# A change to a kernel

A Trainium2 kernel in raw Bass. Each change is traced through the code before it is run; then its result is given, and at the end why.

## The inputs

From the reference program:

~~~python
kernel_name = 'mk_flamingo_gated_d1_seqx_r4_05d586'
~~~

The reference program's inputs, by name, type and shape:

~~~text
x: float32 [16, 128, 256]
ctx_1024: float32 [16, 128, 256]
fside_BxS2_0: float32 [16, 128]
itok_BxS2_0_7: int32 [16, 128]
mask_BxS2_bf0: bool [16, 128]
g_xattn: float32 [1]
g_ffn: float32 [1]
L0_xattn_Wq: float32 [256, 256]
L0_xattn_Wk_b: float32 [8, 256, 256]
L0_xattn_Wv_b: float32 [8, 256, 256]
L0_xattn_Wo: float32 [256, 256]
L0_xattn_bo: float32 [256]
L0_ffn_w_router: float32 [256]
L0_ffn_W_qkv: float32 [768, 256]
L0_ffn_W_out: float32 [256, 256]
L0_ffn_g1: float32 [256]
L0_ffn_g2: float32 [256]
L0_ffn_W1: float32 [682, 256]
L0_ffn_W2: float32 [682, 256]
L0_ffn_W3: float32 [256, 682]
~~~

## The kernel

This version passes the check below. Parts that the changes do not touch are left out, as marked.

~~~python
import numpy as np
import concourse.bass as bass
from concourse import mybir
from contextlib import ExitStack
F32 = mybir.dt.float32
BF16 = mybir.dt.bfloat16
I32 = mybir.dt.int32
U32 = mybir.dt.uint32
U8 = mybir.dt.uint8
ALU = mybir.AluOpType
ACT = mybir.ActivationFunctionType
AX = mybir.AxisListType
P = 128
B = 16
D = 256
KC = D // P
H = 16
HD = D // H
G = 4
C = H // G
SLOT = P // G
E = 8
NTILE = B + E
DFF = 682
FC = 6
DFFP = FC * P
NEG = -float(2 ** 100)
SCALE = 1.0 / float(HD) ** 0.5
LN_EPS = 1e-5
RMS_EPS = 1e-6
# ... lines 31 to 36 stand in the diff
    with stack:
        def sb(name, shape, dt=F32):
            return stack.enter_context(nc.sbuf_tensor(name, shape, dt))
        def pair(name, shape, dt=F32):
            return [sb(f"{name}{s}", shape, dt) for s in range(NS)]
        def sem(name):
            return stack.enter_context(nc.semaphore(name))
        def sems(name, n=NS):
            return [sem(f"{name}{s}") for s in range(n)]
# ... lines 46 to 55 left out
        dve_held = sb("dve_held", [1, 1])
# ... lines 57 to 61 left out
        scan_keep = sb("scan_keep", [P, E, B])
        ones_e = sb("ones_e", [P, E])
# ... lines 64 to 75 stand in the diff
        w3_pad = sb("w3_pad", [P, FC, D])
        g1_col = sb("g1_col", [P, KC])
        g2_col = sb("g2_col", [P, KC])
# ... lines 79 to 100 left out
        expert_f = sb("expert_f", [1, NTILE])
        expert_i = sb("expert_i", [1, NTILE], I32)
        table_zero = sb("table_zero", [NTILE, P])
# ... lines 104 to 118 stand in the diff
        pow_in = pair("pow_in", [P, 2])
        pow_out = pair("pow_out", [P, 2])
        any_open = pair("any_open", [P, 1])
# ... lines 122 to 127 left out
        xn_t = pair("xn_t", [P, KC, P])
        q_t = pair("q_t", [P, C, P])
        k_t = pair("k_t", [P, C, P])
        q_aug = pair("q_aug", [P, C, P])
# ... lines 132 to 139 stand in the diff
        score = pair("score", [P, 1])
        score_wide = pair("score_wide", [P, P])
        h = pair("h", [P, D])
        h_t = pair("h_t", [P, KC, P])
        x2 = pair("x2", [P, D])
        h2 = pair("h2", [P, D])
        h2_t = pair("h2_t", [P, KC, P])
        probs_flat = [t[:, :, :, :].rearrange("p g c m -> p (g c m)") for t in probs]
# ... lines 148 to 153 stand in the diff
        def bank(s, g):
            return banks[4 * s + g]
        bucket_loaded = sem("bucket_loaded")
        small_loaded = sem("small_loaded")
        rows_loaded = sem("rows_loaded")
        weights_loaded = sem("weights_loaded")
        wkv_loaded = sem("wkv_loaded")
        pool_const = sem("pool_const")
        pool_step = sem("pool_step")
        pool_carried = sem("pool_carried")
        consts_ready = sem("consts_ready")
# ... lines 165 to 178 left out
        ctx_gathered = sems("ctx_gathered", UN)
        ctx_turned = sems("ctx_turned", UN)
        ctx_t_ready = sems("ctx_t_ready", UN)
        kv_in_psum = sems("kv_in_psum", UN)
        kv_copied = sems("kv_copied", UN)
        kv_stored = sems("kv_stored", UN)
# ... lines 185 to 188 left out
        v1_ready = sems("v1_ready")
        v2_ready = sems("v2_ready")
        x_bias_ready = sems("x_bias_ready")
        dve_step = sems("dve_step")
# ... lines 193 to 195 left out
        xn_ready = sems("xn_ready")
        xn_in_psum = sems("xn_in_psum")
        xn_t_ready = sems("xn_t_ready")
        q_in_psum = sems("q_in_psum")
        k_in_psum = sems("k_in_psum")
# ... lines 201 to 205 left out
        max_in_psum = sems("max_in_psum")
        q_aug_ready = sems("q_aug_ready")
# ... lines 208 to 216 stand in the diff
        h_ready = sems("h_ready")
        h_in_psum = sems("h_in_psum")
        h_t_ready = sems("h_t_ready")
        h2_ready = sems("h2_ready")
# ... lines 221 to 227 left out
        out_ready = sems("out_ready")
        out_stored = sems("out_stored")
        block = stack.enter_context(nc.Block())
        @block.sync
        def _(sp):
            sp.dma_start(bucket_i[:, :], bucket_t).then_inc(bucket_loaded, 16)
            sp.dma_start(wkv_sb[:, :, :, :].rearrange("p a e n -> p (a e n)"), wkv).then_inc(wkv_loaded, 16)
            sp.wait_ge(table_filled, 16 * B)
            sp.dma_start(table_rows[:, :], token_of_slot.rearrange("(t m) o -> t (m o)", m=P)).then_inc(table_loaded, 16)
            def load_x(s, it):
                sp.dma_start(x_sb[s][:, :], x[bass.ds(NS * it + s, 1), :, :].rearrange("a p d -> (a p) d")
# ... lines 239 to 261 stand in the diff
                sp.wait_ge(kv_stored[j], 16 * (NTILE // UN))
        @block.gpsimd
        def _(pool):
# ... lines 265 to 288 left out
            for g in range(G):
                ins = pool.affine_select(out=minus_one_rows[:, :], in_=minus_one_rows[:, :], compare_op=ALU.not_equal,
# ... lines 291 to 298 left out
            pool.tensor_copy(ident_b[:, :], ident[:, :]).then_inc(consts_ready, 1)
            pool.wait_ge(consts_ready, 1)
            pool.wait_ge(table_zeroed, 16)
            pool.wait_ge(slots_ready, 1)
            for b in range(B):
                pool.indirect_dma_start(out=token_of_slot, out_offset=bass.IndirectOffsetOnAxis(ap=slot_u[:, b:b + 1], axis=0),
# ... lines 305 to 332 stand in the diff
                carry(NTILE + NS * it + s)
                pool.indirect_dma_start(out=kv_raw[s][:, :], out_offset=None, in_=kv_sorted,
                                        in_offset=bass.IndirectOffsetOnAxis(ap=kv_index[s][:, 0:1], axis=0)
                                        ).then_inc(kv_gathered[s], 16)
            def spread_kv(s, it):
                pool.tensor_copy(k_pad[s][:, :, 0:HD], kv_raw[s][:, 0:D].rearrange("p (h d) -> p h d", h=H)
                                 ).then_inc(k_pad_ready[s], 1)
                pool.tensor_copy(v1[s][:, :, 0:HD], kv_raw[s][:, D:2 * D].rearrange("p (h d) -> p h d", h=H)
# ... lines 341 to 377 stand in the diff
            act.dma_start(gates_raw[:, 1:2], g_f.rearrange("(a n) -> a n", a=1).to_broadcast([P, 1])).then_inc(small_loaded, 16)
            act.dma_start(g1_col[:, :], g1).then_inc(small_loaded, 16)
# ... lines 380 to 382 left out
            act.dma_start(router_row[:, :], w_router.rearrange("(a n) -> a n", a=1).to_broadcast([P, D])).then_inc(small_loaded, 16)
            act.dma_start(bias_row[:, :], bo.rearrange("(a n) -> a n", a=1).to_broadcast([P, D])).then_inc(small_loaded, 16)
# ... lines 385 to 405 stand in the diff
                act.wait_ge(xn_in_psum[s], it + 1)
                act.activation(xn_t[s][:, :, :], three(bank(s, 0)[:, 0:D]), ACT.Copy).then_inc(xn_t_ready[s], 1)
            def copy_qk(s, u):
                act.wait_ge(q_in_psum[s], u + 1)
                act.activation(q_t[s][:, :, :], bank(s, 1)[:, :].rearrange("p (c m) -> p c m", c=C),
                               ACT.Copy).then_inc(q_t_ready[s], 1)
                act.wait_ge(k_in_psum[s], u + 1)
                act.activation(k_t[s][:, :, :], bank(s, 2)[:, :].rearrange("p (c m) -> p c m", c=C),
                               ACT.Identity, bias=minus_one_rows[:, 0:1]).then_inc(k_t_ready[s], 1)
            def copy_v(s, it):
                act.wait_ge(v_in_psum[s], it + 1)
                act.activation(v2[s][:, :, 0:HD], bank(s, 3)[:, 0:D].rearrange("p (h d) -> p h d", h=H),
                               ACT.Copy).then_inc(v2_ready[s], 1)
            def exponentials(s, u):
                act.wait_ge(scores_t_ready[s], u + 1)
# ... lines 421 to 429 stand in the diff
            def copy_h2(s, it):
                act.wait_ge(h2_in_psum[s], it + 1)
                act.activation(h2_t[s][:, :, :], three(bank(s, 0)[:, 0:D]), ACT.Copy).then_inc(h2_t_ready[s], 1)
            def tanh_half(s, it):
                act.wait_ge(ff_a_ready[s], it + 1)
# ... lines 435 to 462 stand in the diff
            pe.wait_ge(onehot_ready, 1)
            pe.matmul(banks[6][:, 0:P], before_b[:, :], onehot_b[:, :, :], start=True, stop=True)
            pe.matmul(banks[7][:, 0:P], ones_b[:, :], onehot_b[:, :, :], start=True, stop=True).then_inc(counts_ready, 1)
            pe.wait_ge(table_loaded, 16)
            pe.transpose(banks[5][:, 0:NTILE], table_rows[:, :], ident[0:NTILE, 0:NTILE]).then_inc(table_turned, 1)
            def turn(dst, src):
                for k in range(KC):
                    ins = pe.transpose(dst[:, k * P:(k + 1) * P], src[:, k * P:(k + 1) * P], ident[:, :])
                return ins
            def turn_tile(j, i):
                pe.wait_ge(ctx_gathered[j], 16 * i + 16)
                turn(banks[j % 2], tile_ctx[j]).then_inc(ctx_turned[j], 1)
# ... lines 475 to 481 stand in the diff
                                    start=(k == 0), stop=(k == KC - 1))
                ins.then_inc(kv_in_psum[j], 1)
# ... lines 484 to 490 stand in the diff
                        if j + 1 >= 2:
# ... lines 492 to 497 stand in the diff
            def project_pad(dst, w, act_t):
                for c in range(C):
                    for k in range(KC):
                        ins = pe.matmul(dst[:, c * P:(c + 1) * P], w[:, k, c * P:(c + 1) * P], act_t[:, k, :],
# ... lines 502 to 514 stand in the diff
                return m[:, :].unsqueeze(1).to_broadcast([P, C, P])
            def scores(s, u):
# ... lines 517 to 522 left out
                for c in range(C):
                    for g in range(G):
                        ins = pe.matmul(bank(s, g)[:, c * P:(c + 1) * P], head(q_t[s], c, g), head(k_t[s], c, g),
                                        start=False, stop=(c == C - 1), skip_group_check=True)
                ins.then_inc(scores_ready[s], 1)
            def turn_max(s, u):
                pe.wait_ge(max_ready[s], u + 1)
                for c in range(C):
                    ins = pe.transpose(bank(s, 0)[:, c * P:(c + 1) * P],
                                       max_pad[s][:, c, :, :].rearrange("p g w -> p (g w)"), ident[:, :])
                ins.then_inc(max_in_psum[s], 1)
            def scores_turned(s, u):
# ... lines 535 to 539 left out
                for c in range(C):
                    for g in range(G):
# ... lines 542 to 563 stand in the diff
                pe.transpose(bank(s, 0)[:, 0:P], score_wide[s][:, :], ident[:, :]).then_inc(score_in_psum[s], 1)
            def turn_h(s, it):
                pe.wait_ge(h_ready[s], it + 1)
                turn(bank(s, 3), h[s]).then_inc(h_in_psum[s], 1)
            def qkv_layer2(s, it):
                pe.wait_ge(h_t_ready[s], it + 1)
                project_pad(bank(s, 1), wq2_pad, h_t[s]).then_inc(q_in_psum[s], 1)
                project_pad(bank(s, 2), wk2_pad, h_t[s]).then_inc(k_in_psum[s], 1)
                for k in range(KC):
                    ins = pe.matmul(bank(s, 3)[:, 0:D], h_t[s][:, k, :], wv2[:, k, :], start=(k == 0), stop=(k == KC - 1))
                ins.then_inc(v_in_psum[s], 1)
            def turn_h2(s, it):
                pe.wait_ge(h2_ready[s], it + 1)
                turn(bank(s, 0), h2[s]).then_inc(h2_in_psum[s], 1)
            def ff_place(s, n, first, second):
                return (bank(s, first)[:, n * P:(n + 1) * P] if n < 4 else bank(s, second)[:, (n - 4) * P:(n - 3) * P])
            def ff_up(s, it):
                pe.wait_ge(h2_t_ready[s], it + 1)
                for w, first, second, done in ((w1_pad, 1, 2, ff_a_ready), (w2_pad, 3, 0, ff_b_ready)):
                    for n in range(FC):
                        for k in range(KC):
                            ins = pe.matmul(ff_place(s, n, first, second), w[:, k, n * P:(n + 1) * P], h2_t[s][:, k, :],
                                            start=(k == 0), stop=(k == KC - 1))
                    ins.then_inc(done[s], 1)
# ... lines 588 to 636 stand in the diff
                ins = dve.tensor_scalar(onehot[:, e, :], bucket_i[:, :], float(e), None, ALU.is_equal)
            ins.then_inc(route, 1)
            dve.wait_ge(route, 1)
            dve.tensor_copy(onehot_b[:, :, :], onehot[:, :, :]).then_inc(onehot_ready, 1)
            dve.wait_ge(consts_ready, 1)
            dve.wait_ge(counts_ready, 1)
            flat = "p e b -> p (e b)"
            dve.tensor_tensor_scan(totals_scan[:, :, :].rearrange(flat), scan_keep[:, :, :].rearrange(flat),
                                   banks[7][:, 0:P], 0.0, ALU.mult, ALU.add).then_inc(route, 1)
# ... lines 646 to 668 left out
            dve.tensor_reduce(slot_f[:, :], rank[:, :, :].rearrange("p e b -> p b e"), AX.X, ALU.add).then_inc(route, 1)
            dve.wait_ge(route, 13)
            dve.tensor_copy(slot_u[:, :], slot_f[:, :]).then_inc(slots_ready, 1)
            for t in (wq_pad, wq2_pad, wk2_pad):
                dve.memset(t[:, :, :], 0.0)
            for t in (w1_pad, w2_pad):
# ... lines 675 to 681 stand in the diff
            def heads(t):
                return t.rearrange("p (h d) -> p h d", h=H)
            for k in range(KC):
# ... lines 685 to 692 left out
            dve.tensor_scalar(open_cols[:, :], pad_cols[:, :], -NEG, NEG, ALU.mult, ALU.add)
            dve.wait_ge(gates_ready, 1)
            dve.tensor_scalar(bias_row[:, :], bias_row[:, :], gates[:, 0:1], None, ALU.mult).then_inc(weights_ready, 1)
# ... lines 696 to 716 stand in the diff
                dve.memset(dve_held[:, :], 0.0)
                step(s, dve.bn_aggr(mean_var[s][:, :], stats[s][:, :]))
# ... lines 719 to 721 left out
                dve.scalar_tensor_tensor(pow_in[s][:, 1:2], pow_in[s][:, 0:1], RMS_EPS, mean_var[s][:, 1:2],
                                         ALU.mult, ALU.add).then_inc(pow_asked[s], 1)
# ... lines 724 to 741 left out
            def maxima(s, u):
                dve.wait_ge(scores_ready[s], u + 1)
                for g in range(G):
                    ins = dve.tensor_reduce(max_pad[s][:, :, g, HD], bank(s, g)[:, :].rearrange("p (c m) -> p c m", c=C),
                                            AX.X, ALU.max)
                ins.then_inc(max_ready[s], 1)
            def join_max(s, u):
                dve.wait_ge(max_in_psum[s], u + 1)
                dve.tensor_tensor(q_aug[s][:, :, :], bank(s, 0)[:, :].rearrange("p (c m) -> p c m", c=C), q_t[s][:, :, :],
# ... lines 751 to 767 stand in the diff
                                          ALU.subtract, ALU.mult))
                dve.tensor_scalar(h[s][:, :], x1[s][:, :], mean_var[s][:, 0:1], pow_out[s][:, 1:2],
                                  ALU.subtract, ALU.mult).then_inc(h_ready[s], 1)
# ... lines 771 to 774 left out
                dve.tensor_copy(score_wide[s][:, :], score[s][:, 0:1].to_broadcast([P, P])).then_inc(score_ready[s], 1)
            def rank_masks(s, it):
# ... lines 777 to 787 left out
            def residual2(s, it):
                dve.wait_ge(mixed_ready[s], 2 * it + 2)
                step(s, dve.tensor_tensor(x2[s][:, :], bank(s, 2)[:, 0:D], y[s][:, :], ALU.add))
                last_step(s)
                step(s, dve.tensor_tensor_reduce(junk[s][:, :], x2[s][:, :], x2[s][:, :], 1.0 / D, 0.0, ALU.mult,
                                                 ALU.add, score[s][:, 0:1]))
                last_step(s)
                dve.tensor_scalar(pow_in[s][:, :], score[s][:, 0:1].to_broadcast([P, 2]), RMS_EPS, None, ALU.add
                                  ).then_inc(pow_asked[s], 1)
            def normalise_x2(s, it):
                dve.wait_ge(pow_ready[s], 3 * it + 3)
                dve.tensor_scalar(h2[s][:, :], x2[s][:, :], pow_out[s][:, 0:1], None, ALU.mult).then_inc(h2_ready[s], 1)
            def swiglu(s, it):
                dve.wait_ge(tanh_ready[s], it + 1)
                dve.scalar_tensor_tensor(silu_a[s][:, 0:512], tanh_a[s][:, 0:512], 1.0, bank(s, 1)[:, :], ALU.add, ALU.mult)
                step(s, dve.scalar_tensor_tensor(silu_a[s][:, 512:DFFP], tanh_a[s][:, 512:DFFP], 1.0,
                                                 bank(s, 2)[:, 0:DFFP - 512], ALU.add, ALU.mult))
                dve.wait_ge(ff_b_ready[s], it + 1)
                last_step(s)
                dve.scalar_tensor_tensor(hidden[s][:, 0:512], bank(s, 3)[:, :], 0.5, silu_a[s][:, 0:512], ALU.mult, ALU.mult)
                dve.scalar_tensor_tensor(hidden[s][:, 512:DFFP], bank(s, 0)[:, 0:DFFP - 512], 0.5, silu_a[s][:, 512:DFFP],
# ... lines 809 to 856 stand in the diff
           L0_xattn_Wv_b, L0_xattn_Wo, L0_xattn_bo, L0_ffn_w_router, L0_ffn_W_qkv, L0_ffn_W_out, L0_ffn_g1,
           L0_ffn_g2, L0_ffn_W1, L0_ffn_W2, L0_ffn_W3):
# ... lines 859 to 883 left out
~~~

## The check

Each version is built for the chip and then run in the instruction-level simulator with its race detector on. The run must end, and the outputs must be finite and agree with the reference within bounds. A version can fail by a data race, a semaphore race, a deadlock, NaN or inf, wrong values, a read of memory that it has not written, or a refusal by the build. The simulator fills memory that was never written with NaN and refuses most reads of bytes that still belong to an earlier tile.

## Change 1, to the kernel above

~~~diff
--- before.py
+++ after.py
@@ -31,6 +31,13 @@
 NS = 2
 NB = B // NS
 UN = 4
+def at_least(eng, sem, n):
+    if not (isinstance(n, int) and n == 0):
+        eng.wait_ge(sem, n)
+def turns(eng, n, body):
+    body(0)
+    with eng.Fori(1, n) as i:
+        body(i)
 def build(nc, x, ctx_in, times, times_t, bucket_t, pad, pad_t, g_x, g_f, wq, wkv, wo, bo,
           w_router, wqkv_t, wout_t, g1, g2, w1t, w2t, w3t, out):
     stack = ExitStack()
@@ -64,12 +71,12 @@
         wkv_sb = sb("wkv_sb", [P, KC, E, 2 * D])
         raw_q = sb("raw_q", [P, KC, D])
         wq_pad = sb("wq_pad", [P, KC, H * SLOT])
-        wo_sb = sb("wo_sb", [P, KC, D])
+        wo_pad = sb("wo_pad", [P, C, D])
         raw_qkv = sb("raw_qkv", [P, KC, 3 * D])
         wq2_pad = sb("wq2_pad", [P, KC, H * SLOT])
         wk2_pad = sb("wk2_pad", [P, KC, H * SLOT])
         wv2 = sb("wv2", [P, KC, D])
-        wout_sb = sb("wout_sb", [P, KC, D])
+        wout_pad = sb("wout_pad", [P, C, D])
         raw_ff = sb("raw_ff", [P, 2, KC, DFF])
         w1_pad = sb("w1_pad", [P, KC, DFFP])
         w2_pad = sb("w2_pad", [P, KC, DFFP])
@@ -104,15 +111,12 @@
         table_rows = sb("table_rows", [NTILE, P])
         table_cols = sb("table_cols", [P, NTILE], U32)
         tile_index = sb("tile_index", [P, UN], U32)
-        tile_ctx = [sb(f"tile_ctx{j}", [P, D]) for j in range(UN)]
-        tile_ctx_t = [sb(f"tile_ctx_t{j}", [P, KC, P]) for j in range(2)]
-        tile_kv = [sb(f"tile_kv{j}", [P, 2 * D]) for j in range(UN)]
         x_sb = pair("x_sb", [P, D])
         kv_index = pair("kv_index", [P, 1], U32)
         kv_raw = pair("kv_raw", [P, 2 * D])
         k_pad = pair("k_pad", [P, H, SLOT])
-        v1 = pair("v1", [P, H, HD + 1])
-        v2 = pair("v2", [P, H, HD + 1])
+        v1 = pair("v1", [P, H, SLOT])
+        v2 = pair("v2", [P, H, SLOT])
         x_bias = pair("x_bias", [P, D])
         stats = pair("stats", [P, 6])
         mean_var = pair("mean_var", [P, 2])
@@ -132,8 +136,9 @@
         max_pad = pair("max_pad", [P, C, G, SLOT])
         probs = pair("probs", [P, G, C, P])
         denom = pair("denom", [P, H])
-        attn = pair("attn", [P, D])
-        attn_t = pair("attn_t", [P, KC, P])
+        mixed_blocks = pair("mixed_blocks", [P, H, SLOT])
+        attn_blocks = pair("attn_blocks", [P, H, SLOT])
+        attn_t = pair("attn_t", [P, C, P])
         x1 = pair("x1", [P, D])
         y = pair("y", [P, D])
         junk = pair("junk", [P, D])
@@ -148,6 +153,10 @@
         tanh_a = [t[:, 0:DFFP] for t in probs_flat]
         silu_a = tanh_a
         hidden = [t[:, DFFP:2 * DFFP] for t in probs_flat]
+        tile_kv = [probs_flat[0][:, j * 2 * D:(j + 1) * 2 * D] for j in range(UN)]
+        tile_ctx = [probs_flat[1][:, j * D:(j + 1) * D] for j in range(UN)]
+        tile_ctx_t = [probs_flat[1][:, (UN + j) * D:(UN + j + 1) * D].rearrange("p (k m) -> p k m", k=KC)
+                      for j in range(2)]
         x3 = pair("x3", [P, D])
         y_out = pair("y_out", [P, D])
         banks = [stack.enter_context(nc.psum_tensor(f"bank{i}", [P, 512], F32)) for i in range(8)]
@@ -208,9 +217,8 @@
         scores_t_ready = sems("scores_t_ready")
         probs_ready = sems("probs_ready")
         pv_ready = sems("pv_ready")
-        attn_ready = sems("attn_ready")
-        attn_in_psum = sems("attn_in_psum")
         attn_t_ready = sems("attn_t_ready")
+        x1_ready = sems("x1_ready")
         mixed_ready = sems("mixed_ready")
         score_ready = sems("score_ready")
         score_in_psum = sems("score_in_psum")
@@ -239,23 +247,28 @@
                              ).then_inc(x_loaded[s], 16)
             for s in range(NS):
                 load_x(s, 0)
-            with sp.Fori(0, NTILE // UN) as i:
+            def store_tiles(i):
                 for j in range(UN):
                     sp.wait_ge(kv_copied[j], i + 1)
                     sp.dma_start(kv_sorted[bass.ds((UN * i + j) * P, P), :], tile_kv[j][:, :]).then_inc(kv_stored[j], 16)
-            def next_loads_and_store(it, more):
+            turns(sp, NTILE // UN, store_tiles)
+            def half(it, s, has_x, has_z, more):
+                if has_z:
+                    sp.wait_ge(out_ready[s], it)
+                    sp.dma_start(out[bass.ds(NS * (it - 1) + s, 1), :, :].rearrange("a p d -> (a p) d"), y_out[s][:, :]
+                                 ).then_inc(out_stored[s], 16)
+                if has_x and more:
+                    sp.wait_ge(x_bias_ready[s], it + 1)
+                    sp.wait_ge(xn_ready[s], it + 1)
+                    load_x(s, it + 1)
+            def rows(it, first=False, last=False, more=True):
                 for s in range(NS):
-                    if more:
-                        sp.wait_ge(x_bias_ready[s], it + 1)
-                        sp.wait_ge(xn_ready[s], it + 1)
-                        load_x(s, it + 1)
-                for s in range(NS):
-                    sp.wait_ge(out_ready[s], it + 1)
-                    sp.dma_start(out[bass.ds(NS * it + s, 1), :, :].rearrange("a p d -> (a p) d"), y_out[s][:, :]
-                                 ).then_inc(out_stored[s], 16)
-            with sp.Fori(0, NB - 1) as it:
-                next_loads_and_store(it, True)
-            next_loads_and_store(NB - 1, False)
+                    half(it, s, not last, not first, more)
+            rows(0, first=True)
+            with sp.Fori(1, NB - 1) as it:
+                rows(it)
+            rows(NB - 1, more=False)
+            rows(NB, last=True)
             for s in range(NS):
                 sp.wait_ge(out_stored[s], 16 * NB)
             for j in range(UN):
@@ -305,28 +318,34 @@
                                         in_=token_ids[:, b:b + 1], in_offset=None).then_inc(table_filled, 16)
             for s in range(NS):
                 pool.memset(k_pad[s][:, :, :], 0.0)
-                pool.memset(v1[s][:, :, :], 1.0)
-                pool.memset(v2[s][:, :, :], 1.0)
+                pool.memset(v1[s][:, :, :], 0.0)
+                pool.memset(v2[s][:, :, :], 0.0)
+                pool.memset(attn_blocks[s][:, :, :], 0.0)
                 pool.memset(max_pad[s][:, :, :, :], 0.0).then_inc(consts_ready, 1)
             pool.wait_ge(consts_ready, 1 + NS)
+            for s in range(NS):
+                pool.memset(v1[s][:, :, HD:HD + 1], 1.0)
+                pool.memset(v2[s][:, :, HD:HD + 1], 1.0).then_inc(consts_ready, 1)
+            pool.wait_ge(consts_ready, 1 + 2 * NS)
             pool.wait_ge(table_ready, 1)
             def hold():
                 pool.wait_ge(table_ready, 1)
             def carry(n):
-                pool.wait_ge(pool_carried, n)
+                at_least(pool, pool_carried, n)
                 pool.tensor_tensor(pool_held[:, :], neg_half[0:1, 0:1], neg_half[0:1, 0:1], ALU.add).then_inc(pool_carried, 1)
-            with pool.Fori(0, NTILE // UN) as i:
+            def gather_tiles(i):
                 hold()
                 for j in range(UN):
-                    pool.wait_ge(ctx_gathered[j], 16 * i)
+                    at_least(pool, ctx_gathered[j], 16 * i)
                 pool.tensor_copy(tile_index[:, :], table_cols[:, bass.ds(UN * i, UN)]).then_inc(index_ready, 1)
                 for j in range(UN):
                     pool.wait_ge(index_ready, i + 1)
-                    pool.wait_ge(ctx_turned[j], i)
+                    at_least(pool, ctx_turned[j], i)
                     carry(UN * i + j)
                     pool.indirect_dma_start(out=tile_ctx[j][:, :], out_offset=None, in_=ctx_in,
                                             in_offset=bass.IndirectOffsetOnAxis(ap=tile_index[:, j:j + 1], axis=0)
                                             ).then_inc(ctx_gathered[j], 16)
+            turns(pool, NTILE // UN, gather_tiles)
             def gather_kv(s, it):
                 pool.tensor_copy(kv_index[s][:, :], slot_u[:, bass.ds(NS * it + s, 1)]).then_inc(kv_index_ready[s], 1)
                 pool.wait_ge(kv_index_ready[s], it + 1)
@@ -341,37 +360,44 @@
                                  ).then_inc(v1_ready[s], 1)
             def add_bias(s, it):
                 pool.wait_ge(x_loaded[s], 16 * it + 16)
-                pool.wait_ge(mixed_ready[s], 2 * it)
+                at_least(pool, x1_ready[s], it)
                 pool.tensor_tensor(x_bias[s][:, :], x_sb[s][:, :], bias_row[:, :], ALU.add).then_inc(x_bias_ready[s], 1)
             def power(s, it, k):
+                if k == 0:
+                    at_least(pool, h2_ready[s], it)
                 pool.wait_ge(pow_asked[s], 3 * it + k + 1)
                 if k == 0:
                     pool.wait_ge(kv_gathered[s], 16 * it + 16)
-                    pool.wait_ge(k_in_psum[s], 2 * it)
-                    pool.wait_ge(pv_ready[s], 2 * it)
+                    at_least(pool, k_in_psum[s], 2 * it)
+                    at_least(pool, pv_ready[s], 2 * it)
                 pool.tensor_tensor(pow_out[s][:, :], pow_in[s][:, :], neg_half[:, :], ALU.pow).then_inc(pow_ready[s], 1)
             for j in range(UN):
                 pool.wait_ge(kv_stored[j], 16 * (NTILE // UN))
             for s in range(NS):
                 gather_kv(s, 0)
             pool.wait_ge(weights_ready, 1)
-            def rows(it, more):
-                for s in range(NS):
+            def half(it, s, has_x, y_it, more):
+                if has_x:
                     power(s, it, 0)
                     spread_kv(s, it)
                     add_bias(s, it)
-                for s in range(NS):
                     if more:
                         hold()
                         pool.wait_ge(v1_ready[s], it + 1)
                         gather_kv(s, it + 1)
-                for s in range(NS):
+                if y_it is not None:
+                    power(1 - s, y_it, 2)
+                if has_x:
                     power(s, it, 1)
-                for s in range(NS):
-                    power(s, it, 2)
-            with pool.Fori(0, NB - 1) as it:
-                rows(it, True)
-            rows(NB - 1, False)
+            def rows(it, first=False, last=False, more=True):
+                half(it, 0, not last, None if first else it - 1, more)
+                if not last:
+                    half(it, 1, True, it, more)
+            rows(0, first=True)
+            with pool.Fori(1, NB - 1) as it:
+                rows(it)
+            rows(NB - 1, more=False)
+            rows(NB, last=True)
         @block.scalar
         def _(act):
             act.dma_start(gates_raw[:, 0:1], g_x.rearrange("(a n) -> a n", a=1).to_broadcast([P, 1])).then_inc(small_loaded, 16)
@@ -385,21 +411,24 @@
             act.dma_start(time_rows[:, :], times.rearrange("(a b) t -> a (b t)", a=1).to_broadcast([P, B * P])).then_inc(rows_loaded, 16)
             act.dma_start(pad_rows[:, :], pad.rearrange("(a b) t -> a (b t)", a=1).to_broadcast([P, B * P])).then_inc(rows_loaded, 16)
             act.dma_start(raw_q[:, :, :], wq.rearrange("(k p) n -> p k n", p=P)).then_inc(weights_loaded, 16)
-            act.dma_start(wo_sb[:, :, :], wo.rearrange("(k p) n -> p k n", p=P)).then_inc(weights_loaded, 16)
             act.dma_start(raw_qkv[:, :, :], wqkv_t.rearrange("(k p) n -> p k n", p=P)).then_inc(weights_loaded, 16)
-            act.dma_start(wout_sb[:, :, :], wout_t.rearrange("(k p) n -> p k n", p=P)).then_inc(weights_loaded, 16)
             act.dma_start(raw_ff[:, 0, :, :], w1t.rearrange("(k p) n -> p k n", p=P)).then_inc(weights_loaded, 16)
             act.dma_start(raw_ff[:, 1, :, :], w2t.rearrange("(k p) n -> p k n", p=P)).then_inc(weights_loaded, 16)
             act.dma_start(w3_pad[:, 0:FC - 1, :], w3t[0:(FC - 1) * P, :].rearrange("(k p) n -> p k n", p=P)).then_inc(weights_loaded, 16)
             act.wait_ge(dve_const, 1)
+            for g in range(G):
+                for dst, src in ((wo_pad, wo), (wout_pad, wout_t)):
+                    act.dma_start(dst[SLOT * g:SLOT * g + HD, :, :],
+                                  src.rearrange("(c g j) n -> g j c n", c=C, g=G)[g]).then_inc(weights_loaded, 16)
             act.dma_start(w3_pad[0:DFF - (FC - 1) * P, FC - 1, :], w3t[(FC - 1) * P:DFF, :]).then_inc(weights_loaded, 16)
             act.wait_ge(small_loaded, 16 * 8)
             act.activation(gates[:, :], gates_raw[:, :], ACT.Tanh).then_inc(gates_ready, 1)
-            with act.Fori(0, NTILE // UN) as i:
+            def copy_tiles(i):
                 for j in range(UN):
                     act.wait_ge(ctx_turned[j], i + 1)
                     act.activation(tile_ctx_t[j % 2][:, :, :], banks[j % 2][:, 0:D].rearrange("p (k m) -> p k m", k=KC),
                                    ACT.Copy).then_inc(ctx_t_ready[j], 1)
+            turns(act, NTILE // UN, copy_tiles)
             def three(t):
                 return t.rearrange("p (k m) -> p k m", k=KC)
             def copy_xn(s, it):
@@ -421,9 +450,6 @@
                 for g in range(G):
                     act.activation(probs[s][:, g, :, :], bank(s, g)[:, :].rearrange("p (c m) -> p c m", c=C),
                                    ACT.Exp, scale=SCALE).then_inc(probs_ready[s], 1)
-            def copy_attn(s, u):
-                act.wait_ge(attn_in_psum[s], u + 1)
-                act.activation(attn_t[s][:, :, :], three(bank(s, 1)[:, 0:D]), ACT.Copy).then_inc(attn_t_ready[s], 1)
             def copy_h(s, it):
                 act.wait_ge(h_in_psum[s], it + 1)
                 act.activation(h_t[s][:, :, :], three(bank(s, 3)[:, 0:D]), ACT.Copy).then_inc(h_t_ready[s], 1)
@@ -435,28 +461,30 @@
                 act.activation(tanh_a[s][:, 0:512], bank(s, 1)[:, :], ACT.Tanh, scale=0.5)
                 act.activation(tanh_a[s][:, 512:DFFP], bank(s, 2)[:, 0:DFFP - 512], ACT.Tanh, scale=0.5
                                ).then_inc(tanh_ready[s], 1)
-            with act.Fori(0, NB) as it:
-                for s in range(NS):
+            def half(it, s, has_x, y_it):
+                t = 1 - s
+                if y_it is not None:
+                    copy_h(t, y_it)
+                    copy_qk(t, 2 * y_it + 1)
+                    copy_v(t, y_it)
+                if has_x:
                     copy_xn(s, it)
-                for s in range(NS):
                     copy_qk(s, 2 * it)
-                for s in range(NS):
+                if y_it is not None:
+                    exponentials(t, 2 * y_it + 1)
+                if has_x:
                     exponentials(s, 2 * it)
-                for s in range(NS):
-                    copy_attn(s, 2 * it)
-                for s in range(NS):
-                    copy_h(s, it)
-                for s in range(NS):
-                    copy_qk(s, 2 * it + 1)
-                    copy_v(s, it)
-                for s in range(NS):
-                    exponentials(s, 2 * it + 1)
-                for s in range(NS):
-                    copy_attn(s, 2 * it + 1)
-                for s in range(NS):
-                    copy_h2(s, it)
-                for s in range(NS):
-                    tanh_half(s, it)
+                if y_it is not None:
+                    copy_h2(t, y_it)
+                    tanh_half(t, y_it)
+            def rows(it, first=False, last=False):
+                half(it, 0, not last, None if first else it - 1)
+                if not last:
+                    half(it, 1, True, it)
+            rows(0, first=True)
+            with act.Fori(1, NB) as it:
+                rows(it)
+            rows(NB, last=True)
         @block.tensor
         def _(pe):
             pe.wait_ge(consts_ready, 1)
@@ -475,7 +503,7 @@
             def project_tile(j, i):
                 expert = nc.tensor.value_load(expert_i[0:1, bass.ds(UN * i + j, 1)], min_val=0, max_val=E - 1)
                 pe.wait_ge(ctx_t_ready[j], i + 1)
-                pe.wait_ge(kv_copied[j], i)
+                at_least(pe, kv_copied[j], i)
                 for k in range(KC):
                     ins = pe.matmul(banks[2 + j][:, :], tile_ctx_t[j % 2][:, k, :],
                                     wkv_sb[:, k, bass.ds(expert, 1), :].rearrange("p a n -> p (a n)"),
@@ -484,7 +512,7 @@
             pe.wait_ge(wkv_loaded, 16)
             pe.wait_ge(experts_ready, 1)
             pe.wait_ge(table_ready, 1)
-            with pe.Fori(0, NTILE // UN) as i:
+            def tiles(i):
                 turn_tile(0, i)
                 for j in range(UN):
                     if j + 1 < UN:
@@ -492,6 +520,7 @@
                             pe.wait_ge(ctx_t_ready[j - 1], i + 1)
                         turn_tile(j + 1, i)
                     project_tile(j, i)
+            turns(pe, NTILE // UN, tiles)
             def turn_xn(s, it):
                 pe.wait_ge(xn_ready[s], it + 1)
                 turn(bank(s, 0), xn[s]).then_inc(xn_in_psum[s], 1)
@@ -502,13 +531,13 @@
                                         start=(k == 0), stop=(k == KC - 1))
                 return ins
             def q_and_k_layer1(s, it):
-                pe.wait_ge(xn_t_ready[s], it + 1)
-                project_pad(bank(s, 1), wq_pad, xn_t[s]).then_inc(q_in_psum[s], 1)
                 pe.wait_ge(k_pad_ready[s], it + 1)
                 for c in range(C):
                     ins = pe.transpose(bank(s, 2)[:, c * P:(c + 1) * P],
                                        k_pad[s][:, G * c:G * c + G, :].rearrange("p g w -> p (g w)"), ident[:, :])
                 ins.then_inc(k_in_psum[s], 1)
+                pe.wait_ge(xn_t_ready[s], it + 1)
+                project_pad(bank(s, 1), wq_pad, xn_t[s]).then_inc(q_in_psum[s], 1)
             def head(t, c, g):
                 return t[SLOT * g:SLOT * g + SLOT, c, :]
             def four(m):
@@ -542,22 +571,17 @@
                         ins = pe.matmul(bank(s, g)[:, c * P:(c + 1) * P], head(k_t[s], c, g), head(q_aug[s], c, g),
                                         start=False, stop=(c == C - 1), skip_group_check=True)
                 ins.then_inc(scores_t_ready[s], 1)
-            def weigh_values(s, u, v, v_sem, n):
-                pe.wait_ge(v_sem[s], n)
+            def weigh_values(s, u, v):
                 for g in range(G):
                     pe.wait_ge(probs_ready[s], G * u + g + 1)
                     for c in range(C):
-                        hh = G * c + g
-                        ins = pe.matmul(bank(s, 0)[:, hh * (HD + 1):(hh + 1) * (HD + 1)], probs[s][:, g, c, :],
-                                        v[s][:, hh, :], start=True, stop=True)
+                        ins = pe.matmul(bank(s, 0)[SLOT * g:SLOT * g + SLOT, c * P:(c + 1) * P], v[s][:, G * c + g, :],
+                                        probs[s][:, g, c, :], start=True, stop=True)
                 ins.then_inc(pv_ready[s], 1)
-            def turn_attn(s, u):
-                pe.wait_ge(attn_ready[s], u + 1)
-                turn(bank(s, 1), attn[s]).then_inc(attn_in_psum[s], 1)
             def mix_heads(s, u, w):
                 pe.wait_ge(attn_t_ready[s], u + 1)
-                for k in range(KC):
-                    ins = pe.matmul(bank(s, 2)[:, 0:D], attn_t[s][:, k, :], w[:, k, :], start=(k == 0), stop=(k == KC - 1))
+                for c in range(C):
+                    ins = pe.matmul(bank(s, 2)[:, 0:D], attn_t[s][:, c, :], w[:, c, :], start=(c == 0), stop=(c == C - 1))
                 ins.then_inc(mixed_ready[s], 1)
             def turn_score(s, it):
                 pe.wait_ge(score_ready[s], it + 1)
@@ -588,49 +612,60 @@
             def ff_down(s, it):
                 pe.wait_ge(hidden_ready[s], it + 1)
                 for n in range(FC):
-                    ins = pe.matmul(bank(s, 1)[:, 0:D], hidden[s][:, n * P:(n + 1) * P], w3_pad[:, n, :],
+                    ins = pe.matmul(bank(s, 3)[:, 0:D], hidden[s][:, n * P:(n + 1) * P], w3_pad[:, n, :],
                                     start=(n == 0), stop=(n == FC - 1))
                 ins.then_inc(ff_ready[s], 1)
-            def attention(it, layer):
-                u = 2 * it + layer
-                for s in range(NS):
-                    if layer == 1:
-                        pe.wait_ge(v2_ready[s], it + 1)
-                    scores(s, u)
-                for s in range(NS):
-                    turn_max(s, u)
-                    scores_turned(s, u)
-                for s in range(NS):
-                    if layer == 0:
-                        weigh_values(s, u, v1, v1_ready, it + 1)
-                    else:
-                        weigh_values(s, u, v2, v2_ready, it + 1)
-                for s in range(NS):
-                    turn_attn(s, u)
-                for s in range(NS):
-                    mix_heads(s, u, wo_sb if layer == 0 else wout_sb)
             pe.wait_ge(weights_ready, 1)
-            pe.wait_ge(consts_ready, 1 + NS)
-            with pe.Fori(0, NB) as it:
-                for s in range(NS):
+            pe.wait_ge(consts_ready, 1 + 2 * NS)
+            def half(it, s, has_x, y_it, has_z):
+                t = 1 - s
+                has_y = y_it is not None
+                if has_y:
+                    turn_h(t, y_it)
+                    turn_score(t, y_it)
+                    qkv_layer2(t, y_it)
+                if has_z:
+                    ff_down(s, it - 1)
+                if has_x:
                     turn_xn(s, it)
-                for s in range(NS):
                     q_and_k_layer1(s, it)
-                attention(it, 0)
-                for s in range(NS):
-                    turn_score(s, it)
-                    turn_h(s, it)
-                for s in range(NS):
-                    qkv_layer2(s, it)
-                attention(it, 1)
-                for s in range(NS):
-                    turn_h2(s, it)
-                for s in range(NS):
-                    ff_up(s, it)
-                for s in range(NS):
-                    ff_down(s, it)
+                if has_y:
+                    pe.wait_ge(v2_ready[t], y_it + 1)
+                    scores(t, 2 * y_it + 1)
+                if has_x:
+                    at_least(pe, out_ready[s], it)
+                    scores(s, 2 * it)
+                if has_y:
+                    turn_max(t, 2 * y_it + 1)
+                    scores_turned(t, 2 * y_it + 1)
+                if has_x:
+                    turn_max(s, 2 * it)
+                    scores_turned(s, 2 * it)
+                if has_y:
+                    weigh_values(t, 2 * y_it + 1, v2)
+                if has_x:
+                    pe.wait_ge(v1_ready[s], it + 1)
+                    weigh_values(s, 2 * it, v1)
+                if has_y:
+                    mix_heads(t, 2 * y_it + 1, wout_pad)
+                if has_x:
+                    mix_heads(s, 2 * it, wo_pad)
+                if has_y:
+                    turn_h2(t, y_it)
+                    ff_up(t, y_it)
+            def rows(it, first=False, last=False):
+                half(it, 0, not last, None if first else it - 1, not first)
+                if not last:
+                    half(it, 1, True, it, not first)
+            rows(0, first=True)
+            with pe.Fori(1, NB) as it:
+                rows(it)
+            rows(NB, last=True)
+            ff_down(1, NB - 1)
         @block.vector
         def _(dve):
+            dve.memset(wo_pad[:, :, :], 0.0)
+            dve.memset(wout_pad[:, :, :], 0.0)
             dve.memset(w3_pad[:, FC - 1, :], 0.0).then_inc(dve_const, 1)
             dve.wait_ge(bucket_loaded, 16)
             for e in range(E):
@@ -675,7 +710,7 @@
                 ins = dve.memset(t[:, :, DFF:DFFP], 0.0)
             ins.then_inc(dve_const, 1)
             dve.wait_ge(dve_const, 2)
-            dve.wait_ge(weights_loaded, 16 * 8)
+            dve.wait_ge(weights_loaded, 16 * (6 + 2 * G))
             dve.wait_ge(small_loaded, 16 * 8)
             def padded(t, k):
                 return t[:, k, :].rearrange("p (h w) -> p h w", h=H)[:, :, 0:HD]
@@ -696,21 +731,20 @@
             dve.wait_ge(weights_ready, 1)
             dve.wait_ge(table_turned, 1)
             dve.tensor_copy(table_cols[:, :], banks[5][:, 0:NTILE]).then_inc(table_ready, 1)
-            with dve.Fori(0, NTILE // UN) as i:
+            def copy_tiles(i):
                 for j in range(UN):
                     dve.wait_ge(kv_in_psum[j], i + 1)
-                    dve.wait_ge(kv_stored[j], 16 * i)
+                    at_least(dve, kv_stored[j], 16 * i)
                     dve.tensor_copy(tile_kv[j][:, :], banks[2 + j][:, :]).then_inc(kv_copied[j], 1)
-            STEPS = 21
-            class Chain:
-                def __init__(self, s, it):
-                    self.s, self.base, self.n = s, STEPS * it, 0
-            chains = {}
+            turns(dve, NTILE // UN, copy_tiles)
+            X_STEPS, Y_STEPS, Z_STEPS = 15, 8, 2
+            ROW_STEPS = X_STEPS + Y_STEPS + Z_STEPS
+            base, count = [0] * NS, [0] * NS
             def step(s, ins):
-                chains[s].n += 1
+                count[s] += 1
                 ins.then_inc(dve_step[s], 1)
             def last_step(s):
-                dve.wait_ge(dve_step[s], chains[s].base + chains[s].n)
+                dve.wait_ge(dve_step[s], base[s] + count[s])
             def moments(s, src):
                 step(s, dve.bn_stats(stats[s][:, :], src))
                 last_step(s)
@@ -751,17 +785,22 @@
                                   ALU.add).then_inc(q_aug_ready[s], 1)
             def divide(s, u):
                 dve.wait_ge(pv_ready[s], u + 1)
-                o = bank(s, 0)[:, 0:H * (HD + 1)].rearrange("p (h d) -> p h d", h=H)
-                step(s, dve.reciprocal(denom[s][:, :].unsqueeze(2), o[:, :, HD:HD + 1]))
-                last_step(s)
-                dve.tensor_tensor(attn[s][:, :].rearrange("p (h d) -> p h d", h=H), o[:, :, 0:HD],
-                                  denom[s][:, :].unsqueeze(2).to_broadcast([P, H, HD]), ALU.mult).then_inc(attn_ready[s], 1)
+                step(s, dve.transpose(mixed_blocks[s][:, :, :].rearrange("p h w -> p (h w)"), bank(s, 0)[:, :]))
+                last_step(s)
+                step(s, dve.reciprocal(denom[s][:, :].unsqueeze(2), mixed_blocks[s][:, :, HD:HD + 1]))
+                last_step(s)
+                step(s, dve.tensor_tensor(attn_blocks[s][:, :, 0:HD], mixed_blocks[s][:, :, 0:HD],
+                                          denom[s][:, :].unsqueeze(2).to_broadcast([P, H, HD]), ALU.mult))
+                last_step(s)
+                dve.transpose(attn_t[s][:, :, :].rearrange("p c m -> p (c m)"),
+                              attn_blocks[s][:, :, :].rearrange("p h w -> p (h w)")).then_inc(attn_t_ready[s], 1)
             def residual1(s, it):
                 dve.wait_ge(mixed_ready[s], 2 * it + 1)
                 dve.wait_ge(x_bias_ready[s], it + 1)
                 step(s, dve.scalar_tensor_tensor(x1[s][:, :], bank(s, 2)[:, 0:D], gates[:, 0:1], x_bias[s][:, :],
                                                  ALU.mult, ALU.add))
                 last_step(s)
+                dve.memset(dve_held[:, :], 0.0).then_inc(x1_ready[s], 1)
             def normalise_x1(s, it):
                 dve.wait_ge(pow_ready[s], 3 * it + 2)
                 step(s, dve.tensor_scalar(y[s][:, :], x1[s][:, :], mean_var[s][:, 0:1], pow_out[s][:, 0:1],
@@ -809,48 +848,59 @@
                                          ALU.mult, ALU.mult).then_inc(hidden_ready[s], 1)
             def residual3(s, it):
                 dve.wait_ge(ff_ready[s], it + 1)
-                step(s, dve.tensor_tensor(x3[s][:, :], bank(s, 1)[:, 0:D], x2[s][:, :], ALU.add))
-                dve.wait_ge(out_stored[s], 16 * it)
+                step(s, dve.tensor_tensor(x3[s][:, :], bank(s, 3)[:, 0:D], x2[s][:, :], ALU.add))
+                at_least(dve, out_stored[s], 16 * it)
                 last_step(s)
                 dve.scalar_tensor_tensor(y_out[s][:, :], x3[s][:, :], gates[:, 1:2], x1[s][:, :], ALU.mult, ALU.add
                                          ).then_inc(out_ready[s], 1)
-            with dve.Fori(0, NB) as it:
-                for s in range(NS):
-                    chains[s] = Chain(s, it)
+            dve.wait_ge(consts_ready, 1 + 2 * NS)
+            def half(it, s, has_x, y_it, has_z):
+                t = 1 - s
+                has_y = y_it is not None
+                if has_z:
+                    swiglu(s, it - 1)
+                if has_x:
                     dve.wait_ge(x_loaded[s], 16 * it + 16)
                     moments(s, x_sb[s][:, :])
                     time_masks(s, it)
-                for s in range(NS):
+                if has_y:
+                    rank_masks(t, y_it)
+                if has_x:
                     normalise_x(s, it)
-                for s in range(NS):
+                if has_z:
+                    residual3(s, it - 1)
+                if has_y:
+                    maxima(t, 2 * y_it + 1)
+                    join_max(t, 2 * y_it + 1)
+                if has_x:
                     maxima(s, 2 * it)
-                for s in range(NS):
                     join_max(s, 2 * it)
-                for s in range(NS):
+                if has_y:
+                    divide(t, 2 * y_it + 1)
+                if has_x:
                     divide(s, 2 * it)
-                for s in range(NS):
+                if has_y:
+                    residual2(t, y_it)
+                    normalise_x2(t, y_it)
+                if has_x:
                     residual1(s, it)
                     moments(s, x1[s][:, :])
-                for s in range(NS):
                     normalise_x1(s, it)
-                for s in range(NS):
-                    rank_masks(s, it)
-                for s in range(NS):
-                    maxima(s, 2 * it + 1)
-                for s in range(NS):
-                    join_max(s, 2 * it + 1)
-                for s in range(NS):
-                    divide(s, 2 * it + 1)
-                for s in range(NS):
-                    residual2(s, it)
-                for s in range(NS):
-                    normalise_x2(s, it)
-                for s in range(NS):
-                    swiglu(s, it)
-                for s in range(NS):
-                    residual3(s, it)
-                for s in range(NS):
-                    assert chains[s].n == STEPS, chains[s].n
+            def rows(it, first=False, last=False):
+                count[:] = [0, 0]
+                if not first:
+                    base[0], base[1] = ROW_STEPS * it - Z_STEPS, ROW_STEPS * it - Y_STEPS - Z_STEPS
+                half(it, 0, not last, None if first else it - 1, not first)
+                if not last:
+                    half(it, 1, True, it, not first)
+                    assert count[0] == ROW_STEPS - Z_STEPS * first, count
+                    assert count[1] == (X_STEPS if first else ROW_STEPS), count
+            rows(0, first=True)
+            with dve.Fori(1, NB) as it:
+                rows(it)
+            rows(NB, last=True)
+            swiglu(1, NB - 1)
+            residual3(1, NB - 1)
 _ORDER = ["x", "ctx", "times", "times_t", "bucket_t", "pad", "pad_t", "g_x", "g_f", "wq", "wkv", "wo", "bo",
           "w_router", "wqkv_t", "wout_t", "g1", "g2", "w1t", "w2t", "w3t"]
 def kernel(x, ctx_1024, fside_BxS2_0, itok_BxS2_0_7, mask_BxS2_bf0, g_xattn, g_ffn, L0_xattn_Wq, L0_xattn_Wk_b,
~~~

### Trace

1. Hunks in order.
   - Helpers `at_least` and `turns`.
   - `wo_pad`, `wout_pad` [P, C, D] replace the two [P, KC, D] weights.
   - Tile staging moves into `probs_flat[0]` and `probs_flat[1]`; `v1`, `v2` widen to SLOT; `mixed_blocks`, `attn_blocks` and a four-chunk `attn_t` appear.
   - `attn_ready` and `attn_in_psum` go; `x1_ready` comes.
   - SP, Pool, ACT, PE and DVE bodies become skewed halves: layer 1 of row s beside layer 2 of row 1-s, with the feed-forward tail (Z) one half later.
   - Eight weight DMAs of 16 partitions; new memsets and `consts_ready` counts.
   - `weigh_values` emits the transposed product by column tile; `ff_down` moves to bank(s,3); k precedes q.
   - `divide` uses two DVE transposes; the step constants are 15, 8, 2.

2. Algebra of the new attention. The matmul has lhsT `v[s][:, G*c+g, :]` (K=128, M=32) and rhs `probs[s][:, g, c, :]` (N=128). Output partition 32g+d, column 128c+m is value d of head 4c+g for query m. Start partitions are 0, 32, 64, 96 with M=32, a legal column tile. All 4x4 pieces fill the bank, so the transpose reads no unwritten PSUM.
   The Trainium skill says DVE transposes independent 32x32 blocks. With m=32b+r, `mixed_blocks[32g+r, 4c+b, d]` gets that value, and d=16 holds the sum because v column HD is 1. The reciprocal and product are therefore per token and head. The return transpose gives `attn_t[32g+d, c, m]`, which meets `wo_pad[32g+j, c, n]` loaded from "(c g j) n". Values agree. VectorE may read fp32 PSUM; only one tensor input is PSUM.

3. Are the padding bytes written? `attn_blocks` is zeroed by Pool before its `consts_ready` increments. DVE waits `1 + 2 * NS` = 5 and PE waits 5. Pool increments: 1, two at the first loop (3), two at the second (5). The memset of column HD follows a wait for 3, so the overlapping writes are ordered across Q7 cores. `wo_pad` and `wout_pad` are zeroed on DVE ahead of the `w3_pad` memset that raises `dve_const`; ACT waits 1 before the partial DMAs. Rows 16..31 of each group stay zero. Closed.

4. Does `weights_loaded` add up? Remaining whole loads are raw_q, raw_qkv, two raw_ff and two w3 parts: 6. The loops add 2*4 = 8. The wait is 16*(6+8) = 224, the full total. DVE waits it before `weights_ready`, which PE waits.

5. Aliased staging. Tile_kv uses 4*512 = 2048 elements, exactly G*C*P. Tile_ctx uses 0..1023 and tile_ctx_t 1024..1535 of row 1. Can `exponentials(0, 0)` overwrite a tile still being stored? Pool waits `kv_stored[j]` at 16*6 for all j before `gather_kv`; then kv_gathered, `k_pad_ready`, `k_in_psum`, `k_t_ready`, scores and `scores_t_ready` lead to the exponential. Row 1 is reached the same way, after PE has finished reading both staging buffers. The peeled trip i=0 drops only waits for 0; i=1..5 keep them, with `carry` values 0..23 consecutive.

6. PSUM within a half, at it=3, s=0, t=1. PE runs turn_h(1,2) into bank(1,3), turn_score into bank(1,0), and qkv into banks 1,2,3 after `h_t_ready`, which ends ACT's read of bank(1,3). `ff_down(0,2)` waits hidden_ready[0]>=3: swiglu has read all four banks of row 0, itself after tanh. It then writes bank(0,3). turn_xn takes bank(0,0), k bank(0,2), q bank(0,1).
   Could `scores(0,6)` write bank(0,3) under `residual3`? It waits `out_ready[s]` >= 3, raised after that read. Could `weigh_values` meet an exponential? It waits `probs_ready` for g=0 before writing bank 0, and later exponentials read other banks. `mix_heads` follows all four waits, so bank 2 is free. `ff_up(t)` waits h2_t_ready, after residual2 read bank 2. Closed.

7. Step counts. Z: swiglu 1 and residual3 1, so 2. Each divide now has three steps rather than one, adding 4 to the old 21: 25 = 15+8+2. The X/Y split also depends on omitted parts of time_masks, normalise and rank_masks; the printed lines do not contradict it. Row 0: first round X+Y = 23, base at it=1 is 25-2 = 23. Row 1: first round 15, base 25-10 = 15. At it=8, base[1]=190, plus Y 8 and Z 2 reaches 200. Good.

8. Deadlock trace. First half (0,0): Pool power 0, spread, bias, gather, power 1. DVE asks 0, normalises, goes through attention, asks 1. Same order. Middle half: Pool does power(s,0), then power(t,2), then power(s,1); DVE asks from moments(s), then residual2(t), then moments(x1). Same order.
   DVE begins with swiglu(s,it-1), whose tanh and ff_b came at the end of the previous half. rank_masks(t) needs turn_score, which PE issues before ff_down and turn_xn. residual3 needs ff_down, already enabled by swiglu; it precedes the maxima, and PE's out_ready wait precedes only `scores(s)`. ACT copies h, layer-2 q/k/v, xn, then layer-1 q/k, matching PE; k before q on PE still satisfies ACT's waits. The tail half does Y(1,7) and Z(0,7), then `ff_down(1,7)` with the final swiglu and residual3.

9. Pool reuse. pow_out[s] for the next row waits `h2_ready[s]` >= it, after normalise_x2 used it. k_pad and v1 wait k_in_psum and pv_ready >= 2*it, reached in the previous half. x_bias waits `x1_ready` >= it; its memset comes after `last_step`, so residual1 has finished reading. `carry` is 24, 25 before `rows`, then in rows 26, 27 and on upwards: the halves call gather_kv in s order. Closed.

10. SP. At it=1 it stores row s of round 0 after out_ready>=1, then loads x for it=2 after x_bias_ready>=2 and xn_ready>=2. Loads end at 7; stores cover rounds 0..7, giving 16*8 per s. residual3 waits out_stored 16*(it-1) before overwriting y_out, so one store per semaphore is in flight.

11. Same-engine chains and aliases in DVE. Every read in divide after the first, which waits pv_ready, follows `last_step`. attn_t is rewritten only after DVE waited mixed_ready for its former use. `hidden` shares probs[s], but PE's ff_down precedes scores(s), so the next exponential follows it. tanh writes follow weigh_values through ff_a_ready. x1 is read by residual3 before residual1 of the same half; x2 and y likewise.

12. Space: staging frees 14 KiB and attn 2 KiB; blocks add 8, weights 4, v 3.75 and attn_t 2 KiB. Net growth is about 1.75 KiB; the full total cannot be formed.

13. Forecast: no fault found. The riskiest access is bank(s,3), shared by the late `ff_down` and early `scores`; `at_least(pe, out_ready[s], it)` closes it. What remains open is the omitted step split and the operand rule for the PSUM-source DVE transpose. A pass is expected.

Verdict before the run: it passes the check (chance of passing: 80 in 100).

### Result

The version passed the check.

## Why change 1 passed

A near version failed with a data race:

~~~text
PsumBankConflict: PSUM bank conflict (core 0): PE WRITE(bank1) and the earlier DVE READ(bank1) both use PSUM bank 1, partitions 0-31, and nothing orders them: the earlier instruction is DVE instruction #174 and engine PE is only synchronized with DVE instructions through #173.
Prior Instruction I-2305 : DVE TensorTensor wait:S[ff_ready0]>=R[DVE_DVE___fori_2218_i_snap_2221] out=[dt.float32@x30_set:[[256, 128], [1, 256]]] in=[dt.float32@bank1_set:[[512, 128], [1, 256]], dt.float32@x20_set:[[256, 128], [1, 256]]] op=AluOpType.add  update:S[dve_step0]++1
[cut]
~~~

From that version to this one:

~~~diff
--- before.py
+++ after.py
@@ -613,5 +613,5 @@
                 pe.wait_ge(hidden_ready[s], it + 1)
                 for n in range(FC):
-                    ins = pe.matmul(bank(s, 1)[:, 0:D], hidden[s][:, n * P:(n + 1) * P], w3_pad[:, n, :],
+                    ins = pe.matmul(bank(s, 3)[:, 0:D], hidden[s][:, n * P:(n + 1) * P], w3_pad[:, n, :],
                                     start=(n == 0), stop=(n == FC - 1))
                 ins.then_inc(ff_ready[s], 1)
@@ -634,4 +634,5 @@
                     scores(t, 2 * y_it + 1)
                 if has_x:
+                    at_least(pe, out_ready[s], it)
                     scores(s, 2 * it)
                 if has_y:
@@ -848,5 +849,5 @@
             def residual3(s, it):
                 dve.wait_ge(ff_ready[s], it + 1)
-                step(s, dve.tensor_tensor(x3[s][:, :], bank(s, 1)[:, 0:D], x2[s][:, :], ALU.add))
+                step(s, dve.tensor_tensor(x3[s][:, :], bank(s, 3)[:, 0:D], x2[s][:, :], ALU.add))
                 at_least(dve, out_stored[s], 16 * it)
                 last_step(s)
~~~

The easiest place to break is the feed-forward result, read late by `residual3` while PE has gone on to the next row. `half` on PE issues `ff_down(s, it - 1)`, then `turn_xn`, the transposes of k and the q projection, into bank(s,0), bank(s,2) and bank(s,1). On DVE `normalise_x(s, it)` stands before `residual3(s, it - 1)`. The q projection's wait on `xn_t_ready` therefore proves nothing about that read.

The near version put the result in bank(s,1). Its message names I-2305, a DVE add waiting `ff_ready0` and reading `bank1`, which is `residual3`, against a PE write. PE was ordered through DVE #173 but not #174. The PE instruction is cut; it is likely the first q matmul.

Here `ff_down` and `residual3` use bank(s,3), which none of those three writes. Its next writer is `scores(s, 2 * it)`, held by `at_least(pe, out_ready[s], it)`. `out_ready` rises on the instruction after `last_step(s)`, so the bank has been read. The wait can be met: `residual3` needs only the earlier `ff_down` and finished stores, and precedes the maxima on DVE.

The deciding rule is the message's: same bank and partitions on two engines need an order. The Trainium skill's PSUM page says the same by bank and quadrant.

On a chip. No chip run of this version is shown, and a pass in the simulator leaves that open.

The trace in hindsight. The forecast was right. Step 6 decided it: it asked whether `scores(0,6)` could overwrite the bank under `residual3` and closed that with `out_ready`.
Step 8, "PE's out_ready wait precedes only `scores(s)`", is false: it stands ahead of every later PE instruction, `turn_max(t)` included. This is harmless because `residual3` precedes `maxima` on DVE.
Step 11, "x2 and y likewise", is false: x2[s] is next written by `residual2` one half later, and y[s], written by `normalise_x1`, is read in the next half.
Steps 7 and 8 leaned on left-out lines (step split, `rank_masks`). The pass settles, for the checker, the step totals and the DVE transpose reading PSUM.

To carry over. When rows are skewed so that a late PSUM read stands after other work on its engine, find the next matmul into that bank and check that its wait is raised after the read, not by an earlier instruction of the reading engine.
